# A change to a kernel

A Trainium2 kernel in raw Bass. Each change is traced through the code before it is run; then its result is given, and at the end why.

## The inputs

From the reference program:

~~~python
kernel_name = 'mk_early_fusion_d2_tok_img768_r4_3fa488'
~~~

The reference program's inputs, by name, type and shape:

~~~text
x: float32 [16, 1, 224, 224]
txt: float32 [16, 128, 192]
L0_tok_W: float32 [192, 256]
L0_attn_W_A: float32 [192, 12]
L0_attn_W_V: float32 [192, 192]
L0_attn_W_proj: float32 [192, 192]
L0_attn_b_proj: float32 [192]
L0_ffn_in_weight: float32 [768, 192]
L0_ffn_in_bias: float32 [768]
L0_ffn_out_weight: float32 [768, 192]
L1_attn_sc_token: float32 [1, 196, 192]
L1_attn_W_qkv: float32 [192, 576]
L1_attn_W_proj: float32 [192, 192]
L1_attn_b_proj: float32 [192]
L1_ffn_w_router: float32 [4, 192]
L1_ffn_gamma1: float32 [192]
L1_ffn_beta1: float32 [192]
L1_ffn_w1: float32 [1344, 192]
L1_ffn_b1: float32 [1344]
L1_ffn_w2: float32 [384, 960]
L1_ffn_b2: float32 [384]
~~~

## The kernel

This version passes the check below. Parts that the changes do not touch are left out, as marked.

~~~python
import numpy as np
import concourse.bass as bass
from concourse import mybir
from contextlib import ExitStack
B = 16
IMG, TXT, SC = 196, 128, 196
N = IMG + TXT
C = 192
P, T = 108, 3
KC = 96
KP = 128
H, D = 12, 16
NK1 = N + SC
TK1, KT1 = P, 5
LAST1 = NK1 - (KT1 - 1) * TK1
TK2, KT2 = P, T
FH = 768
FT = FH // 128
E, CAP = 4, N // 2
SCK = (128, C - 128)
PAD = 8 * ((CAP + 7) // 8) - CAP
ROUNDS = (CAP + PAD) // 8
NF = N // 2 + 1
FW = 82
SCALE = float(D) ** -0.5
Q_PARTS = (0, 0, 0, 1, 1, 2)
K_PARTS = (0, 1, 2, 0, 1, 0)
GROUPS = 3
# ... lines 29 to 45 stand in the diff
    "inv_0.1 inv_1.0 inv_1.1 s r proj_0.0 proj_0.1 proj_1 s ln2_0 a",
)
OFF_1 = {"den": -1, "recip": -1, "spread": -1, "norm": -1, "proj4": -1, "ln4": -1, "hx": -1, "t4": -1, "t5": -1,
         "log": -1, "exp": -1, "prob": -1, "prt": -1, "v": 0, "pack2": 0, "hab": 0,
         "t2": 1, "hid": 1, "out": 1, "hc": 1, "ln3": 1, "t3": 1, "qk": 1, "todram": 1, "pack0": 1, "pack1": 1,
         "tok": 2, "hb": 2, "ln1": 2, "t1": 2, "zv": 2, "val": 2, "zs": 2, "zt": 2, "dft": 2, "of": 2, "inv": 2,
         "proj": 2, "ln2_0": 2, "ln2": 1, "xload": 3}
ORDER_2 = (
    "a m m m v_0.0 s m p den m s m pack2 v_0.1 m m s scale0 v_1.0 m scale1",
    "p spread0 s m s m m s s qk0 s spread1 s recip qk1 p r a s s todram qk2",
    "a s",
    "m m m s p s m out_0.0 yload s m m m s a s s norm m m p m out_0.1",
    "out_0.2 m s m out_0.3 s s pack0 a",
    "r p out_1.0 s out_1.1 s s a",
    "fin_0.0 s s m a s s p m",
    "fin_0.1 s s a m s s m fin_1.0 s m s p m m s hold end hid0 hid1 pack1 m m m s tload hid2 p m m",
    "a hid3 r hid4 hid5",
)
OFF_2 = {"den": -1, "recip": -1, "spread": -1, "norm": -1, "fin": -1, "end": -1, "v": 0, "out": 0, "pack2": 0,
         "tload": 0, "hold": -1, "yload": 2, "scale": 1, "qk": 1, "hid": 1, "todram": 1, "pack0": 1, "pack1": 1}
BY_DVE = ("zt", "inv", "proj", "out", "proj4", "log", "prt", "fin", "qk")
BY_ACT = ("tok", "t1", "zv", "val", "dft", "t2", "hid", "t3", "v", "t4", "t5")
def has(i, lo, hi):
    return not isinstance(i, int) or lo <= i <= hi
def stem(name):
    return name.rstrip("0123456789").rstrip("_") if name[:2] != "ln" else name[:3]
def number(name):
    tail = name[len(name.rstrip("0123456789")):]
    return int(tail) if tail else 0
def base(step):
    return step if step in BY_DVE + BY_ACT else stem(step)
class Signal:
    def __init__(self, sem, per, primed=1, first=0):
        self.sem, self.per, self.primed, self.first, self.passed = sem, per, primed, first, 0
    def at(self, i, n):
        return (i + self.primed) * self.per + n
class Ring:
    def __init__(self, name, banks, uses, signal, first):
        self.banks, self.nb, self.side, self.shared = banks, banks.shape[1], 0, ()
        self.start = {use: u for u, (use, _) in enumerate(uses)}
        self.uses = [who for _, who in uses]
# ... lines 87 to 92 left out
    def skip(self, eng, who, i, use):
        u = self.start[use]
        if who == "pe":
# ... lines 96 to 98 left out
            eng.sem_inc(self.full.sem, 1)
        elif self.uses[u] == who:
            s = self.free[who]
            eng.wait_ge(s.sem, s.at(i, self.uses[:u].count(who)))
            eng.sem_inc(s.sem, 1)
# ... lines 104 to 123 left out
    def at(self, i, use):
        return self.banks[:, self.side if self.sharing(i) else self.start[use] % self.nb, :]
# ... lines 126 to 130 left out
class Attention:
    def __init__(self, name, kt, rows, halves, values, order, offsets, lin, mps, signal, first):
# ... lines 133 to 140 left out
        for slot, words in enumerate(order):
# ... lines 142 to 144 left out
            for word in words.split():
                step, _, part = word.partition(".")
                offset = offsets.get(step, offsets.get(base(step)))
# ... lines 148 to 165 left out
                else:
                    self.items.append(("step", step, int(part or 0)))
                    self.parts[step] = int(part or 0) + 1
                    if base(step) in BY_DVE + BY_ACT and not int(part or 0):
                        lin_uses.append((step, "dve" if base(step) in BY_DVE else "act"))
# ... lines 171 to 174 left out
        self.lin_end = sum(kind == "step" and what in self.lin.start and not part for kind, what, part in self.items[:self.end])
# ... lines 176 to 193 left out
    def live(self, item, i):
        kind, what, _ = item
        if kind == "p":
            return False
        if kind == "step":
# ... lines 199 to 202 left out
def build(nc, A):
    fp32, bf16, i32 = mybir.dt.float32, mybir.dt.bfloat16, mybir.dt.int32
    ALU, ACT, AX = mybir.AluOpType, mybir.ActivationFunctionType, mybir.AxisListType
    ctx = ExitStack()
    with ctx:
        def sb(name, shape, dt=fp32):
            return ctx.enter_context(nc.sbuf_tensor(name, shape, dt))
        primed = []
        def signal(name, per=1, prime=1, first=0):
            s = Signal(ctx.enter_context(nc.semaphore(name)), per, prime - first, first)
            if per and prime:
                primed.append(s)
            return s
# ... lines 216 to 219 left out
        b_p0 = sb("b_p0", [P, C])
        w_in = sb("w_in", [KP, 2, FH])
        b_in = sb("b_in", [128, FT])
        w_out = sb("w_out", [128, FT, C])
        w_qkv = sb("w_qkv", [KP, 2, 3 * C])
        w_p1 = sb("w_p1", [128, GROUPS, C])
        b_p1 = sb("b_p1", [P, C])
        w_r = sb("w_r", [KC, 2, E])
        gamma = sb("gamma", [KC, 2])
        beta = sb("beta", [KC, 2])
        w_1 = sb("w_1", [KP, 2, FH + 3 * C])
        w_2 = sb("w_2", [128, FT, C])
        w_2a = sb("w_2a", [128, GROUPS, C])
        b_2 = sb("b_2", [P, 2, C])
        ident = sb("ident", [128, 128])
        identb = sb("identb", [128, 128], bf16)
        dft = sb("dft", [KP, T, 2, 2, FW])
        idft = sb("idft", [KP, 2, 2, N // 2])
        cum = sb("cum", [B * E, B * E])
        cum8 = sb("cum8", [B * E, B * 8])
        dsm = sb("dsm", [P, 36])
        drec = sb("drec", [P, 36])
        bc = sb("bc", [128, GROUPS, N])
        pT = sb("pT", [128, 2, IMG])
        hin = sb("hin", [P, T, C])
        hb = sb("hb", [P, T, C])
        h = sb("h", [P, T, C])
        xn1 = sb("xn1", [P, T, C])
# ... lines 248 to 257 stand in the diff
        nmz = sb("nmz", [H, 1])
        zsum = sb("zsum", [H, 1])
        zrec = sb("zrec", [H, 1])
        zexp = sb("zexp", [H, N])
        vz = sb("vz", [KP, T, C + H])
        vf = sb("vf", [FW, 2, 2, C + H])
        ta = sb("ta", [FW, 2, C])
        of = sb("of", [KP, 2, 2, C])
        aT = sb("aT", [KP, 2, N])
        even = sb("even", [KC, 2, N // 2])
        g = sb("g", [128, FT, N])
        piece = sb("piece", [KP, 3, 3, N], bf16)
        rest = sb("rest", [KP, 3, N])
        qpack = sb("qpack", [KP, H, N], bf16)
        kpack = sb("kpack", [KP, H, NK1], bf16)
        v1 = sb("v1", [KP, KT1, H, 32])
        mxh = sb("mxh", [P, 4, T, 2])
        mx = sb("mx", [P, T, 4])
        mr = sb("mr", [P, T, 4])
        mp = sb("mp", [P, T, 3, 4], bf16)
        mT = sb("mT", [12, N], bf16)
        prob = sb("prob", [128, NP, N])
        av = sb("av", [128, GROUPS, N])
        ha = sb("ha", [P, T, C])
        hc = sb("hc", [P, T, C])
        hab = sb("hab", [P, T, C])
        xna = sb("xna", [P, T, C])
        xn5 = sb("xn5", [P, T, C])
# ... lines 286 to 291 left out
        hx = sb("hx", [P, T, C])
# ... lines 293 to 330 left out
        def item(eng, who, i, att, quad, sums, maxima, rows, step, entry):
# ... lines 332 to 349 left out
            elif kind == "p":
                if isinstance(i, int) and i in PICKED[att is two]:
                    step("p", 0, 0, "p", None, i)
            elif what == "shared":
                if isinstance(i, int) and i == -1:
                    step(what, 0, 0, what, None, i)
            else:
                j = i + att.offsets[what if what in att.offsets else base(what)]
                if has(j, 0, B - 1):
                    step(base(what), number(what), part, what, j, i)
                elif what in att.lin.start and not part:
                    att.lin.skip(eng, who, i, what)
        def iteration(eng, who, i, att, quad, sums, maxima, rows, step):
            for n, entry in enumerate(att.items):
                first, last = (isinstance(i, int) and i == k for k in (att.first_pass, B))
                if not (first and n < att.begin or last and n >= att.end):
                    item(eng, who, i, att, quad, sums, maxima, rows, step, entry)
        def woven(i):
            def held(entry):
                kind, what, _ = entry
                if i == B - 1:
                    return kind == "m" and what[0] == 0 and ("r", 2, 0) not in passed
                return kind == "a" and what == two.kt - 1 and not any(x[1] == "proj4_1" for x in passed)
# ... lines 373 to 381 left out
            return order + [(two, x) for _, x in rest]
# ... lines 383 to 393 left out
                run(i)
                after.get(i, nothing)()
            with eng.Fori(1, PICKED[0][0]) as i:
                run(i)
            after.get(PICKED[0][0] - 1, nothing)()
            for i in range(PICKED[0][0], B - 1):
                run(i)
                after.get(i, nothing)()
        def second_loop(eng, run, after):
            for i in PICKED[1]:
                run(i)
                after.get(i, nothing)()
            with eng.Fori(PICKED[1][-1] + 1, B - 2) as i:
                run(i)
            for i in range(B - 2, B + 1):
                run(i)
        def nothing(*_):
            pass
        def comes_first(att, j):
            return att is two and isinstance(j, int) and j == 0
        loads_first, loads, setup_dve, setup_pe, setup_act, setup_pool, sc_first, sc_rest, sc_mid, sc_pieces, sc_scr, sc_pack = (
            signal(n, 0) for n in ("loads_first", "loads", "setup_dve", "setup_pe", "setup_act", "setup_pool", "sc_first",
                                   "sc_rest", "sc_mid", "sc_pieces", "sc_scr", "sc_pack"))
        x_in = signal("x_in", 48, prime=0)
        hb_ready = signal("hb_ready")
        hab_ready = signal("hab_ready")
        hc_ready = signal("hc_ready")
        ln1_done = signal("ln1_done")
# ... lines 422 to 427 stand in the diff
        even_ready = signal("even_ready", 2)
        lg_ready = signal("lg_ready")
        pe_ready = signal("pe_ready")
        pr_ready = signal("pr_ready")
        hx_ready = signal("hx_ready")
        spilled = signal("spilled", 48)
        picks_in = signal("picks_in", 0)
        picked = signal("picked", 0)
        picks_out = signal("picks_out", 0)
        pick_sums = signal("pick_sums", 0)
        pick_step = signal("pick_step", 0)
        moe_in = signal("moe_in", 96)
        tail_in = signal("tail_in", 32)
        yT_ready = signal("yT_ready", 2)
        fin_ready = signal("fin_ready")
        stored = signal("stored", 16)
# ... lines 444 to 450 stand in the diff
        LOADS = [
            (w_in, A["w_in"]), (b_in, A["b_in"]), (w_qkv, A["w_qkv"]), (w_out, A["w_out"]),
            (w_r, A["w_r"]), (gamma, A["gamma"]), (beta, A["beta"]), (w_p1, A["w_p1"]), (w_1, A["w_1"]),
            (cum, A["cum"]), (cum8, A["cum8"])]
        HALF = B * E // 2
        NFIRST, NLOAD = len(FIRST) + 1, len(LOADS) + 7
        w_2s = prob[:, 0:6, 0:C]
        w_2as = prob[:, 6:9, 0:C]
        def tiles2(bank):
            return bank.rearrange("p (t c) -> p t c", t=2)[:, :, 0:C]
        @block.sync
        def _(sp):
            for s in primed:
                sp.sem_inc(s.sem, s.at(s.first, 0) + s.passed)
            for dst, src in FIRST:
                sp.dma_start(dst.ap(), src).then_inc(loads_first.sem, 16)
            sp.dma_start(b_p0[:, :], A["b_p0"].partition_broadcast(P)).then_inc(loads_first.sem, 16)
            for dst, src in LOADS[:4]:
                sp.dma_start(dst.ap(), src).then_inc(loads.sem, 16)
            sp.dma_start(xS[0:KC, :, N:NK1], A["sc"]).then_inc(loads.sem, 16)
            for dst, src in LOADS[4:]:
                sp.dma_start(dst.ap(), src).then_inc(loads.sem, 16)
            sp.dma_start(w_2[:, :, :], A["w_2"][:, 0]).then_inc(loads.sem, 16)
            sp.dma_start(w_2s, A["w_2"][:, 1]).then_inc(loads.sem, 16)
            sp.dma_start(w_2a[:, :, :], A["w_2a"][0]).then_inc(loads.sem, 16)
            sp.dma_start(w_2as, A["w_2a"][1]).then_inc(loads.sem, 16)
            sp.dma_start(b_p1[:, :], A["b_p1"].partition_broadcast(P)).then_inc(loads.sem, 16)
            sp.dma_start(b_2[:, :, :], A["b_2"].partition_broadcast(P)).then_inc(loads.sem, 16)
            def shared_keys():
                sp.wait_ge(setup_pool.sem, MEMSETS_POOL)
# ... lines 481 to 502 left out
            def pack(att, j, q):
                sp.wait_ge(att.scr_in.sem, att.scr_in.at(j, 128))
                sp.sem_inc(gate_sp.sem)
# ... lines 506 to 514 left out
            def denominators(att, name, k, j):
                if name == "den":
# ... lines 517 to 527 left out
                else:
# ... lines 529 to 532 left out
                    for hd in range(4):
                        sp.dma_start(bc[32 * hd:32 * hd + D, :, :], rec_d[hd].partition_broadcast(D)).then_inc(att.bc_in.sem, 16)
            def first_step(name, k, c, what, j, i):
# ... lines 536 to 539 left out
                elif name in ("den", "spread"):
# ... lines 541 to 543 left out
                elif name == "hx":
                    sp.wait_ge(hx_ready.sem, hx_ready.at(j, 1))
                    sp.dma_start(hx_d[j], hx[:, :, :]).then_inc(spilled.sem, 16)
                elif name == "prt":
                    front.emptied(sp, i, "prt")
                    sp.sem_inc(gate_sp.sem)
                    sp.dma_start(pr_d[bass.ds(j * E, E), :], prT[:, :]).then_inc(spilled.sem, 16)
                elif name == "t5" and k == 1:
                    front.emptied(sp, i, "t5_1")
# ... lines 553 to 570 left out
            def second_step(name, k, c, what, j, i):
# ... lines 572 to 575 left out
                elif name == "todram":
                    to_dram(two, j)
                elif name in ("den", "spread"):
                    denominators(two, name, k, j)
                elif name == "pack":
                    pack(two, j, k)
                elif name == "end":
                    sp.wait_ge(fin_ready.sem, fin_ready.at(j, 1))
                    sp.dma_start(A["out"][j].rearrange("(t p) c -> p t c", p=P), fin[:, :, :]).then_inc(stored.sem, 16)
                elif name == "tload":
                    sp.wait_ge(fin_ready.sem, fin_ready.at(j - 1, 1))
                    sp.dma_start(gm8[:, :, :], gm_d[:, :, bass.ds(j * 8, 8)]).then_inc(tail_in.sem, 16)
                    sp.dma_start(hxb[:, :, :], hx_d[j]).then_inc(tail_in.sem, 16)
            none = (nothing,) * 4
            first_loop(sp, lambda i: iteration(sp, "sp", i, one, *none, first_step),
                       {PICKED[0][0] - 1: lambda: fetch_picks(0), PICKED[0][-1]: begin_second})
            turn(sp, lambda i, x: item(sp, "sp", i, one, *none, first_step, x), lambda i, x: item(sp, "sp", i, two, *none, second_step, x))
            fetch_picks(1)
            second_loop(sp, lambda i: iteration(sp, "sp", i, two, *none, second_step), {PICKED[1][-1]: lambda: store_picks(1)})
            sp.wait_ge(stored.sem, stored.at(B - 1, 16))
        @block.gpsimd
        def _(pool):
            def load_x(j):
                pool.dma_start(pT[:, :, :], A["x"][j]).then_inc(x_in.sem, 16)
                pool.dma_start(hin[IMG - P:P, 1, :], A["txt"][j, 0:2 * P - IMG, :]).then_inc(x_in.sem, 16)
                pool.dma_start(hin[:, 2, :], A["txt"][j, 2 * P - IMG:TXT, :]).then_inc(x_in.sem, 16)
            load_x(0)
            for n, (x, value) in enumerate(((of[64:KP, :, :, :], 0.0), (xS[KC:KP, :, :], 0.0), (v1[:, :, :, :], 0.0),
# ... lines 604 to 610 stand in the diff
            pool.wait_ge(setup_pool.sem, MEMSETS_POOL)
            def shared_pieces():
                for m, p in enumerate(SCK):
                    pool.wait_ge(sc_rest.sem, m + 1)
                    nc.gpsimd.tensor_copy(piece[0:p, m, 1, 0:SC], rest[0:p, m, 0:SC]).then_inc(sc_mid.sem, 1)
                    pool.wait_ge(sc_mid.sem, m + 1)
                    nc.gpsimd.tensor_tensor(piece[0:p, m, 2, 0:SC], rest[0:p, m, 0:SC], piece[0:p, m, 1, 0:SC],
                                            ALU.subtract).then_inc(sc_pieces.sem, 1)
            def both_layers():
                pool.wait_ge(loads.sem, 16 * NLOAD)
                nc.gpsimd.tensor_tensor(w_2[:, :, :], w_2[:, :, :], w_2s, ALU.add).then_inc(setup_pool.sem, 1)
                nc.gpsimd.tensor_tensor(w_2a[:, :, :], w_2a[:, :, :], w_2as, ALU.add).then_inc(setup_pool.sem, 1)
                nc.gpsimd.tensor_tensor(b_2[:, 0], b_2[:, 0], b_2[:, 1], ALU.add).then_inc(setup_pool.sem, 1)
                pool.wait_ge(setup_pool.sem, SETUP_POOL - 1)
                nc.gpsimd.memset(prob[KC:KP, :, :], 0.0).then_inc(setup_pool.sem, 1)
                pool.wait_ge(setup_pool.sem, SETUP_POOL)
            def parts(att, ring, j, i, m):
                ring.emptied(pool, i, f"qk{m}")
                pool.wait_ge(att.scr_in.sem, att.scr_in.at(j, 0))
                if comes_first(att, j):
                    pool.wait_ge(one.scr_in.sem, one.scr_in.at(B - 1, 128))
                pool.sem_inc(gate_pool.sem)
                nc.gpsimd.tensor_copy(piece[:, m, 1, :], rest[:, m, :]).then_inc(att.second.sem, 1)
# ... lines 634 to 643 stand in the diff
                    pool.wait_ge(hb_ready.sem, hb_ready.at(j - 1, 1))
                    pool.sem_inc(gate_pool.sem)
                    load_x(j)
                elif name == "hx":
                    pool.wait_ge(ln4_done.sem, ln4_done.at(j, 1))
                    pool.wait_ge(spilled.sem, spilled.at(j, 0))
                    nc.gpsimd.tensor_tensor(hx[:, :, :], ha[:, :, :], xna[:, :, :], ALU.add).then_inc(hx_ready.sem, 1)
                elif name == "hab":
                    front.emptied(pool, i, "proj4_1")
                    pool.wait_ge(hc_ready.sem, hc_ready.at(j, 1))
                    for t in range(T):
                        done = nc.gpsimd.tensor_tensor(hab[:, t, :], hc[:, t, :], b_p1[:, :], ALU.add)
                    done.then_inc(hab_ready.sem, 1)
                elif name == "hc":
                    front.emptied(pool, i, "out_1")
                    pool.wait_ge(hab_ready.sem, hab_ready.at(j - 1, 1))
                    pool.sem_inc(gate_pool.sem)
                    nc.gpsimd.tensor_copy(hc[:, :, :], h[:, :, :]).then_inc(hc_ready.sem, 1)
                elif name == "hb":
                    if isinstance(i, int) and i == -2:
                        pool.wait_ge(loads_first.sem, 16 * NFIRST)
                    else:
                        front.emptied(pool, i - 1, "proj_1")
                    front.emptied(pool, i, "tok")
                    pool.wait_ge(x_in.sem, x_in.at(j, 48))
                    for t in range(T):
                        done = nc.gpsimd.tensor_tensor(hb[:, t, :], hin[:, t, :], b_p0[:, :], ALU.add)
                    done.then_inc(hb_ready.sem, 1)
                elif name == "qk":
                    parts(one, front, j, i, k)
            def second_step(name, k, c, what, j, i):
                if name == "qk":
                    parts(two, moe, j, i, k)
                elif name == "hold":
# ... lines 678 to 681 left out
                    pool.sem_inc(gate_pool.sem)
# ... lines 683 to 689 left out
        def _(act):
            def shared_keys():
# ... lines 692 to 694 left out
                act.wait_ge(setup_pool.sem, MEMSETS_POOL)
# ... lines 696 to 699 left out
            def transposed(ring, i, what, dst, k):
                ring.filled(act, i, what)
                nc.scalar.copy(dst[0:KC, k, 0:N], ring.at(i, what)[0:KC, 0:N]).then_inc(ring.free["act"].sem, 1)
# ... lines 703 to 723 left out
            def by_two(ring, i, what, k, dst):
                tiles = slice(0, 2) if k == 0 else slice(2, 3)
                ring.filled(act, i, what)
                nc.scalar.copy(dst[0:P, tiles, 0:C], tiles2(ring.at(i, what))[0:P, 0:2 - k]).then_inc(ring.free["act"].sem, 1)
            def first_step(name, k, c, what, j, i):
# ... lines 729 to 733 left out
                if name == "tok":
# ... lines 735 to 737 left out
                    nc.scalar.copy(hin[:, 0, :], b[0:P, 0, :])
                    nc.scalar.copy(hin[0:IMG - P, 1, :], b[0:IMG - P, 1, :]).then_inc(front.free["act"].sem, 1)
# ... lines 740 to 751 left out
                elif name == "zv":
                    act.wait_ge(nmz_ready.sem, nmz_ready.at(j, 1))
                    nc.scalar.activation(zexp[:, :], front.at(i, "zv")[0:H, 0:N], ACT.Exp, bias=nmz[:, 0:1],
# ... lines 755 to 767 left out
                elif name == "exp":
# ... lines 769 to 787 left out
            def quad(att, i, n):
                if att is one and isinstance(i, int) and i == 0 and n == 0:
                    act.wait_ge(setup_pool.sem, SETUP_POOL)
# ... lines 791 to 797 left out
            def sums(att, j, i, slot):
                if slot % att.kt == att.kt - 1:
                    q = slot // att.kt
                    act.wait_ge(att.summed.sem, att.summed.at(j, 4 * (slot + 1)))
                    if q == 0 and att is one:
                        att.lin.emptied(act, i, "proj4_1")
                    elif q == 0:
                        act.wait_ge(att.normed.sem, att.normed.at(i - 1, 1))
                        if comes_first(att, j):
                            front.emptied(act, B, "proj4_1")
# ... lines 808 to 815 left out
                act.dma_start(qpack[6 * D:6 * D + 3, 4 * q:4 * q + 4, :], mT[:, :]).then_inc(att.rows_in.sem, 16)
            first_loop(act, lambda i: iteration(act, "act", i, one, quad, sums, nothing, rows, first_step),
                       {-2: lambda: act.wait_ge(loads.sem, 16 * NLOAD)})
            turn(act, lambda i, x: item(act, "act", i, one, quad, sums, nothing, rows, first_step, x),
                 lambda i, x: item(act, "act", i, two, quad, sums, nothing, rows, second_step, x))
            second_loop(act, lambda i: iteration(act, "act", i, two, quad, sums, nothing, rows, second_step), {})
        @block.vector
        def _(dve):
            for x in (xT1[KC:KP, :, :], aT[KC:KP, :, :], vz[KC:KP, :, :], xT2[KC:KP, :, :], qpack[KC:KP, :, :], cntb[:, :, :],
                      selall[:, :], gateall[:, :], work[:, :]):
                nc.vector.memset(x, 0.0).then_inc(setup_dve.sem, 1)
            dve.wait_ge(setup_dve.sem, SETUP_DVE - 1)
            def shared_keys():
                dve.wait_ge(loads_first.sem, 16 * NFIRST)
                nc.vector.tensor_copy(identb[:, :], ident[:, :]).then_inc(setup_dve.sem, 1)
                for m, p in enumerate(SCK):
                    dve.wait_ge(sc_first.sem, m + 1)
                    nc.vector.tensor_tensor(rest[0:p, m, 0:SC], mps[0:p, m, 0:SC], piece[0:p, m, 0, 0:SC],
                                            ALU.subtract).then_inc(sc_rest.sem, 1)
            links = [0]
            def link(ins):
                links[0] += 1
                ins.then_inc(dve_link.sem, 1)
                dve.wait_ge(dve_link.sem, links[0])
            def restart():
                links[0] = 0
                dve.sem_clear(dve_link.sem)
            def statistics(src):
# ... lines 844 to 879 stand in the diff
                nc.vector.tensor_tensor(dst[:, t, :], tiles2(ring.at(i, what))[0:P, 0:2 - k, :], add[:, t, :],
                                        ALU.add).then_inc(ring.free["dve"].sem, 1)
            def rests(att, ring, j, i, what, m):
                ring.filled(dve, i, what)
                dve.wait_ge(att.first.sem, att.first.at(j, m + 1))
                if att is one and isinstance(j, int) and j == 0:
                    dve.wait_ge(sc_pieces.sem, 2)
                if comes_first(att, j):
                    dve.wait_ge(one.third.sem, one.third.at(B - 1, 3))
                dve.wait_ge(att.third.sem, att.third.at(j - 1, m + 1))
                nc.vector.tensor_tensor(rest[:, m, :], ring.at(i, what)[:, 0:N], piece[:, m, 0, :],
                                        ALU.subtract).then_inc(ring.free["dve"].sem, 1)
            def invert(att, j):
                dve.wait_ge(att.den_in.sem, att.den_in.at(j, 16))
                dve.wait_ge(att.rec_out.sem, att.rec_out.at(j - 1, 16))
                if comes_first(att, j):
                    dve.wait_ge(one.rec_out.sem, one.rec_out.at(B - 1, 16))
                nc.vector.reciprocal(drec[:, :], dsm[:, :]).then_inc(att.inverted.sem, 1)
            def normalise(att, j, nav):
                dve.wait_ge(att.bc_in.sem, att.bc_in.at(j, 64))
                for x, q0, q1 in nav:
                    done = nc.vector.tensor_tensor(x, av[:, q0:q1, :], bc[:, q0:q1, :], ALU.mult)
                done.then_inc(att.normed.sem, 1)
            turns = [0, 0]
            def pick(k):
                half = slice(HALF * k, HALF * (k + 1))
                at, turns[k] = turns[k], turns[k] + 1
                if at == 0:
                    dve.wait_ge(picks_in.sem, 16 * (k + 1))
                    nc.vector.memset(work[half, N:], 2.0)
                    nc.vector.tensor_copy(work[half, 0:N], pall[half, :]).then_inc(pick_step.sem, 1)
                if at >= 2 * ROUNDS:
                    return
                dve.wait_ge(pick_step.sem, (2 * ROUNDS + 1) * k + at + 1)
                if at % 2 == 0:
                    nc.vector.max(top8[half, :], work[half, :]).then_inc(pick_step.sem, 1)
                else:
                    nc.vector.match_replace(work[half, :], top8[half, :], work[half, :], -1.0).then_inc(pick_step.sem, 1)
            def first_step(name, k, c, what, j, i):
                free = front.free["dve"].sem
                if name == "shared":
                    shared_keys()
                    return
                if c != one.parts[what] - 1:
                    return
                if name == "p":
                    pick(0)
                elif name == "ln1":
# ... lines 928 to 942 stand in the diff
                                            negate=True).then_inc(nmz_ready.sem, 1)
                elif name == "zs":
                    front.emptied(dve, i, "zv")
                    link(nc.vector.reciprocal(zrec[:, :], zsum[:, :]))
                    nc.vector.tensor_scalar(zexp[:, :], zexp[:, :], zrec[:, 0:1], 1.0 / N, ALU.mult,
                                            ALU.mult).then_inc(zs_ready.sem, 1)
                elif name == "zt":
                    front.filled(dve, i, "zt")
                    nc.vector.tensor_copy(vz[0:P, :, C:C + H], front.at(i, "zt")[0:P, 0:T * H]
                                          .rearrange("p (t h) -> p t h", t=T)).then_inc(free, 1)
                elif name == "of":
                    front.emptied(dve, i, "dft_1")
                    def times(dst, part, other):
                        return nc.vector.tensor_tensor(
                            dst.rearrange("p f (h d) -> p f h d", d=D),
                            vf[:, part, :, 0:C].rearrange("p f (h d) -> p f h d", d=D),
                            vf[:, other, :, C:C + H].rearrange("p f (h a) -> p f h a", a=1).broadcast_to([FW, 2, H, D]),
                            ALU.mult)
                    times(of[0:FW, 0], 0, 0)
                    times(of[0:FW, 1], 1, 0)
                    link(times(ta[:, :, :], 1, 1))
                    link(nc.vector.tensor_tensor(of[0:FW, 0], of[0:FW, 0], ta[:, :, :], ALU.add))
                    link(times(ta[:, :, :], 0, 1))
                    nc.vector.tensor_tensor(of[0:FW, 1], of[0:FW, 1], ta[:, :, :], ALU.subtract).then_inc(of_ready.sem, 1)
                elif name == "inv":
                    front.filled(dve, i, what)
                    dve.wait_ge(even_ready.sem, even_ready.at(j, k + 1))
                    odd = front.at(i, what)[0:KC, 256:256 + N // 2]
                    nc.vector.tensor_tensor(aT[0:KC, k, 0:N // 2], even[:, k, :], odd, ALU.add)
                    nc.vector.tensor_tensor(aT[0:KC, k, N // 2:N], even[:, k, :], odd, ALU.subtract).then_inc(free, 1)
                elif name == "proj":
                    if k == 0:
                        dve.wait_ge(hb_ready.sem, hb_ready.at(j, 1))
                        dve.wait_ge(hc_ready.sem, hc_ready.at(j - 1, 1))
                    residual(front, i, what, k, h, hb)
                elif name == "out":
                    residual(front, i, what, k, h, h)
                elif name == "qk":
                    rests(one, front, j, i, what, k)
                elif name == "recip":
                    invert(one, j)
                elif name == "norm":
                    normalise(one, j, [(av[:, :, :], 0, 3)])
                elif name == "proj4":
                    if k == 0:
                        dve.wait_ge(hab_ready.sem, hab_ready.at(j, 1))
                        dve.wait_ge(hx_ready.sem, hx_ready.at(j, 0))
                    residual(front, i, what, k, ha, hab)
                elif name == "ln4":
                    if k == 0:
# ... lines 993 to 1008 stand in the diff
                    link(nc.vector.tensor_reduce(lmx[:, :], lgp, AX.X, ALU.max))
                    for t in range(T):
                        done = nc.vector.tensor_scalar(lg[:, t, :], lgp[:, t, :], lmx[:, t:t + 1], None, ALU.subtract)
                    done.then_inc(free, 1)
                    front.emptied(dve, i, "log")
                    nc.vector.tensor_copy(nta[:, :], lmx[:, :]).then_inc(lg_ready.sem, 1)
                elif name == "prob":
                    dve.wait_ge(pe_ready.sem, pe_ready.at(j, 1))
                    link(nc.vector.tensor_reduce(lmx[:, :], pr[:, :, :], AX.X, ALU.add))
                    link(nc.vector.reciprocal(nta[:, :], lmx[:, :]))
                    for t in range(T):
                        done = nc.vector.tensor_scalar(pr[:, t, :], pr[:, t, :], nta[:, t:t + 1], None, ALU.mult)
                    done.then_inc(pr_ready.sem, 1)
                elif name == "prt":
                    front.filled(dve, i, "prt")
                    dve.wait_ge(spilled.sem, spilled.at(j, 0))
                    nc.vector.tensor_copy(prT[:, :], front.at(i, "prt")[0:E, 0:N]).then_inc(free, 1)
            def counts_out(k):
                half, cols = slice(HALF * k, HALF * (k + 1)), slice(B * 4 * k, B * 4 * (k + 1))
                assert turns[k] >= 2 * ROUNDS
                dve.wait_ge(pick_step.sem, (2 * ROUNDS + 1) * (k + 1))
                nc.vector.tensor_scalar(selall[half, :], work[half, 0:N], 0.0, None, ALU.is_lt).then_inc(picked.sem, 1)
                dve.wait_ge(picked.sem, 4 * k + 1)
                nc.vector.tensor_tensor(gateall[half, :], selall[half, :], pall[half, :], ALU.mult).then_inc(picked.sem, 1)
                dve.wait_ge(pick_sums.sem, 2 * k + 1)
                nc.vector.tensor_copy(cntall[half, :], lin[half, 0, 0:N]).then_inc(picked.sem, 1)
                dve.wait_ge(pick_sums.sem, 2 * k + 2)
                nc.vector.tensor_copy(gmall[:, :, cols], lin[0:P, 1, 0:T * B * 8].rearrange("p (t k) -> p t k", t=T)[:, :, cols]
                                      ).then_inc(picked.sem, 1)
            def maxima(att, i, q, n):
# ... lines 1039 to 1046 left out
                src = [mxh[:, :, :, s].rearrange("p h t -> p t h") for s in range(2)]
                if att.halves == 2:
                    link(nc.vector.tensor_tensor(mx[:, :, :], src[0], src[1], ALU.min))
                else:
                    link(nc.vector.tensor_copy(mx[:, :, :], src[0]))
                link(nc.vector.tensor_copy(mp[:, :, 0, :], mx[:, :, :]))
                link(nc.vector.tensor_tensor(mr[:, :, :], mx[:, :, :], mp[:, :, 0, :], ALU.subtract))
                link(nc.vector.tensor_copy(mp[:, :, 1, :], mr[:, :, :]))
                nc.vector.tensor_tensor(mp[:, :, 2, :], mr[:, :, :], mp[:, :, 1, :], ALU.subtract).then_inc(att.maxed.sem, 1)
            def second_step(name, k, c, what, j, i):
# ... lines 1057 to 1060 left out
                elif name == "scale":
                    dve.wait_ge(moe_in.sem, moe_in.at(j, 96))
                    moe.filled(dve, i, "v_1")
                    nc.vector.tensor_tensor(yT[:, k, :], yB[:, k, :], cntb[:, k, :], ALU.mult).then_inc(yT_ready.sem, 1)
                elif name == "qk":
                    rests(two, moe, j, i, what, k)
                elif name == "out":
# ... lines 1068 to 1070 left out
                    for t in range(2 - k):
                        done = nc.vector.tensor_tensor(acc[:, 2 * k + t, :], tiles2(moe.at(i, what))[0:P, t, :], b_2[:, 0, :], ALU.add)
# ... lines 1073 to 1076 left out
                elif name == "recip":
# ... lines 1078 to 1081 left out
                elif name == "end":
# ... lines 1083 to 1085 left out
                    link(nc.vector.tensor_tensor(
                        fin[:, :, :].rearrange("p t (k c) -> p (t k) c", k=8), acc2[:, :, :].rearrange("p t (k c) -> p (t k) c", k=8),
                        gm8[:, :, :].rearrange("p t (k a) -> p (t k) a", a=1).broadcast_to([P, T * 8, C // 8]), ALU.mult))
                    nc.vector.tensor_tensor(fin[:, :, :], fin[:, :, :], hxb[:, :, :], ALU.add).then_inc(fin_ready.sem, 1)
# ... lines 1090 to 1100 left out
        def _(pe):
            mm = nc.tensor.matmul
            pe.wait_ge(loads_first.sem, 16 * NFIRST)
            pe.wait_ge(setup_dve.sem, SETUP_DVE - 1)
            pe.wait_ge(setup_pool.sem, 1)
            def weights_in():
                pe.wait_ge(loads.sem, 16 * NLOAD)
                pe.wait_ge(setup_pool.sem, MEMSETS_POOL)
# ... lines 1109 to 1119 left out
            def shared_in():
                pe.wait_ge(setup_dve.sem, SETUP_DVE)
# ... lines 1122 to 1124 left out
            def transposes(ring, i, what, k, src):
                b = ring.bank(pe, i, what)
                for t in range(T):
                    done = nc.tensor.transpose(b[0:KC, t * P:(t + 1) * P],
                                               src[:, t, k * KC:(k + 1) * KC], ident[0:P, 0:P])
# ... lines 1130 to 1150 left out
            def quad(att, i, n):
# ... lines 1152 to 1154 left out
                if n == 0 and att is one and isinstance(i, int) and i == 0:
                    pe.wait_ge(setup_pool.sem, SETUP_POOL)
# ... lines 1157 to 1163 left out
            def sums(att, j, i, slot):
                kt = att.kt
                q, k = divmod(slot, kt)
                if slot == 0:
                    att.lin.emptied(pe, i, "v_1")
# ... lines 1169 to 1192 left out
            def rows(att, i, q):
                bank = att.mps.bank(pe, i, ("r", q))
                pe.wait_ge(att.maxed.sem, att.maxed.at(att.batch(i, q), q + 1))
                pe.sem_inc(gate_pe.sem)
# ... lines 1197 to 1202 left out
            def first_step(name, k, c, what, j, i):
# ... lines 1204 to 1217 left out
                elif name == "t1":
                    pe.wait_ge(ln1_done.sem, ln1_done.at(j, 1))
                    transposes(front, i, what, k, xn1)
                elif name == "zv":
                    front.emptied(pe, i, "t1_1")
# ... lines 1223 to 1226 left out
                elif name == "val":
                    front.emptied(pe, i, "t1_1")
                    by_token(front, i, what, 2 * k + c, *pair(xT1, w_v0), P, last)
                elif name == "zt":
                    b = front.bank(pe, i, what)
                    pe.wait_ge(zs_ready.sem, zs_ready.at(j, 1))
                    pe.sem_inc(gate_pe.sem)
# ... lines 1234 to 1256 left out
                elif name == "t2":
                    pe.wait_ge(ln2_done.sem, ln2_done.at(j, 1))
                    transposes(front, i, what, k, xn2)
# ... lines 1260 to 1266 left out
                elif name == "t3":
                    pe.wait_ge(ln3_done.sem, ln3_done.at(j, 1))
                    transposes(front, i, what, k, xn3)
# ... lines 1270 to 1279 left out
                elif name == "t4":
                    pe.wait_ge(ln4_done.sem, ln4_done.at(j, 1))
                    transposes(front, i, what, k, xna)
# ... lines 1283 to 1296 left out
                elif name == "t5":
                    pe.wait_ge(ln4_done.sem, ln4_done.at(j, 2))
                    transposes(front, i, what, k, xn5)
# ... lines 1300 to 1405 left out
~~~

## The check

Each version is built for the chip and then run in the instruction-level simulator with its race detector on. The run must end, and the outputs must be finite and agree with the reference within bounds. A version can fail by a data race, a semaphore race, a deadlock, NaN or inf, wrong values, a read of memory that it has not written, or a refusal by the build. The simulator fills memory that was never written with NaN and refuses most reads of bytes that still belong to an earlier tile. The race detector takes semaphore waits and drains, with what follows from them, as order. Queue order serves between TensorE's matmuls and transposes, except in the row-tile case below; on another engine it does not order a compute instruction's write after an earlier compute instruction's read, whatever the distance. It also counts as data races, when nothing orders them, two engines on one PSUM bank and 32-partition quadrant, reads included; two matmuls from different row tiles of one tiling mode into one bank and quadrant; and two Pool instructions in which different Q7 cores both read or both write the same 16 partitions, the cores being counted from each operand's start partition. A wait on an engine's compute instruction covers its earlier compute instructions. Most reads of SBUF or PSUM bytes last written under another tensor's name are refused, padding included.

## Change 1, to the kernel above

~~~diff
--- before.py
+++ after.py
@@ -29,17 +29,17 @@
 NP = 12
 EPS4, EPS5 = 1e-5, 1e-6
 ORDER_1 = (
-    "a ln2_1 m m m s v_0.0 s ln2_2 ln2_3 s s m v_0.1 m s m p v_1.0 s recip s",
+    "a ln2_1 m m m s v_0.0 s ln2_3 s s m v_0.1 m s m p v_1.0 s recip s",
     "t2_0 m a m s t2_1 m m s",
     "m s a s m hid0 m hid1 pack2",
     "m hid2 shared hid3 s m s m hid4 m m p norm a m",
     "hid5 m m s s m proj4_0.0 m den m proj4_0.1 s spread0 spread1 proj4_1 s s ln4_0 a s hx ln4_1 r ln4_2 s",
     "out_0.0 m m out_0.1 a m p out_0.2 m ln4_3 out_0.3 m out_1.0 m out_1.1",
     "s m s ln3_0 tok.0 s tok.1 m m m s hab t4_0 t4_1 ln3_1 s m hb m a m log m s t5_0",
-    "exp p m ln3_2 s s ln3_3 t5_1 s m m s a",
+    "exp p m s s ln3_3 t5_1 s m m s a",
     "s prob m t3_0 hc m s t3_1 m a ln1_0 m qk0 m m qk1 s m s qk2 s s ln1_1 p r",
     "s todram s prt a s s",
-    "a s t1_0 t1_1 s s ln1_2 ln1_3 zv s",
+    "a s t1_0 t1_1 s s ln1_3 zv s",
     "val_0.0 zs val_0.1 s val_1 pack0 zt s m m m dft_0.0 m m xload p pack1 m a m s m m dft_0.1 m s m m dft_1.0 m m",
     "m dft_1.1 s m of s a s",
     "s m s m m a s inv_0.0 s m m p s m s m m s",
@@ -248,10 +248,10 @@
         xn2 = sb("xn2", [P, T, C])
         xn3 = sb("xn3", [P, T, C])
         st = sb("st", [P, T, 6])
-        mv = sb("mv", [P, T, 2])
-        var = sb("var", [P, 2 * T])
-        rs = sb("rs", [P, 2 * T])
-        nt = sb("nt", [P, 2 * T])
+        mean = [sb(f"mean{n}", [P, T, 2]) for n in range(4)]
+        root = [sb(f"root{n}", [P, 2, T]) for n in range(4)]
+        vars4 = sb("vars4", [P, 4, 2, T])
+        minus_half = sb("minus_half", [P, 2, T])
         xT1 = sb("xT1", [KP, 2, N])
         xT2 = sb("xT2", [KP, 2, N])
         xS = sb("xS", [KP, 2, NK1])
@@ -422,6 +422,9 @@
         ln2_done = signal("ln2_done")
         ln3_done = signal("ln3_done")
         ln4_done = signal("ln4_done", 2)
+        spread_known = [signal(f"ln{n + 1}_spread") for n in range(4)]
+        root_known = [signal(f"ln{n + 1}_root") for n in range(4)]
+        vars_known = [signal(f"ln{n + 1}_vars", 2 if n == 3 else 1) for n in range(4)]
         nmz_ready = signal("nmz_ready")
         zs_ready = signal("zs_ready")
         of_ready = signal("of_ready")
@@ -444,7 +447,7 @@
         held = signal("held")
         dve_link = signal("dve_link", 0)
         gate_pe, gate_pool, gate_sp = signal("gate_pe", 0), signal("gate_pool", 0), signal("gate_sp", 0)
-        MEMSETS_POOL, SETUP_POOL, SETUP_DVE = 10, 14, 10
+        MEMSETS_POOL, SETUP_POOL, SETUP_DVE = 11, 15, 10
         block = ctx.enter_context(nc.Block())
         FIRST = [(w_tok, A["w_tok"]), (ident, A["ident"]), (w_a, A["w_a"]), (w_v0, A["w_v0"]), (dft, A["dft"]),
                  (idft, A["idft"]), (w_p0, A["w_p0"])]
@@ -604,7 +607,7 @@
                                             (kpack[KC:KP, :, :], 0.0), (yA[KC:KP, :, :], 0.0),
                                             (v1[:, 0:KT1 - 1, :, D:D + 1], 1.0), (v1[0:LAST1, KT1 - 1, :, D:D + 1], 1.0),
                                             (kpack[6 * D:6 * D + 3, :, :], 1.0), (yA[KC:KC + 1, :, :], 1.0),
-                                            (bc[:, :, :], 1.0))):
+                                            (bc[:, :, :], 1.0), (minus_half[:, :, :], -0.5))):
                 if n:
                     pool.wait_ge(setup_pool.sem, n)
                 nc.gpsimd.memset(x, value).then_inc(setup_pool.sem, 1)
@@ -634,10 +637,24 @@
                 pool.wait_ge(att.second.sem, att.second.at(j, m + 1))
                 nc.gpsimd.tensor_tensor(piece[:, m, 2, :], rest[:, m, :], piece[:, m, 1, :],
                                         ALU.subtract).then_inc(att.third.sem, 1)
+            def reciprocal_roots(n, j):
+                pool.wait_ge(spread_known[n].sem, spread_known[n].at(j, 1))
+                pool.sem_inc(gate_pool.sem)
+                nc.gpsimd.tensor_scalar(vars4[:, n, 0], mean[n][:, :, 1], EPS4, None, ALU.add).then_inc(vars_known[n].sem, 1)
+                if n == 3:
+                    nc.gpsimd.tensor_scalar(vars4[:, n, 1], mean[n][:, :, 1], 1.0 + EPS5, EPS4 * EPS5, ALU.mult,
+                                            ALU.add).then_inc(vars_known[n].sem, 1)
+                w = 2 if n == 3 else 1
+                pool.wait_ge(vars_known[n].sem, vars_known[n].at(j, w))
+                nc.gpsimd.tensor_tensor(root[n][:, 0:w, :], vars4[:, n, 0:w, :], minus_half[:, 0:w, :],
+                                        ALU.pow).then_inc(root_known[n].sem, 1)
             def first_step(name, k, c, what, j, i):
                 if name == "shared":
                     shared_pieces()
                     both_layers()
+                elif name in ("ln1", "ln2", "ln3", "ln4"):
+                    if k == 1:
+                        reciprocal_roots(number(name) - 1, j)
                 elif name == "xload":
                     front.filled(pool, i, "tok")
                     pool.wait_ge(ln1_done.sem, ln1_done.at(j - 1, 1))
@@ -844,36 +861,23 @@
                 for t in range(T):
                     done = nc.vector.bn_stats(st[:, t, :], src[:, t, :])
                 link(done)
-            def newton(w, times):
-                for _ in range(times):
-                    link(nc.vector.tensor_tensor(nt[:, 0:w], rs[:, 0:w], rs[:, 0:w], ALU.mult))
-                    link(nc.vector.scalar_tensor_tensor(nt[:, 0:w], nt[:, 0:w], -0.5, var[:, 0:w], ALU.mult, ALU.mult))
-                    link(nc.vector.scalar_tensor_tensor(rs[:, 0:w], nt[:, 0:w], 1.5, rs[:, 0:w], ALU.add, ALU.mult))
-            def variances(w):
+            def variances(n):
                 for t in range(T):
-                    done = nc.vector.bn_aggr(mv[:, t, :], st[:, t, :])
-                link(done)
-                done = nc.vector.tensor_scalar(var[:, 0:T], mv[:, :, 1], EPS4, None, ALU.add)
-                if w > T:
-                    done = nc.vector.tensor_scalar(var[:, T:2 * T], mv[:, :, 1], 1.0 + EPS5, EPS4 * EPS5, ALU.mult, ALU.add)
-                link(done)
-                link(nc.vector.tensor_scalar(rs[:, 0:w].bitcast(i32), var[:, 0:w].bitcast(i32), -0.5, 1597463007.0,
-                                             ALU.mult, ALU.add))
-            def normalised(src, dst, scales):
+                    done = nc.vector.bn_aggr(mean[n][:, t, :], st[:, t, :])
+                done.then_inc(spread_known[n].sem, 1)
+            def normalised(src, dst, n, scales):
                 for t in range(T):
-                    done = nc.vector.tensor_scalar(dst[:, t, :], src[:, t, :], mv[:, t, 0:1], scales[:, t:t + 1],
+                    done = nc.vector.tensor_scalar(dst[:, t, :], src[:, t, :], mean[n][:, t, 0:1], scales[:, t:t + 1],
                                                    ALU.subtract, ALU.mult)
                 return done
-            def layernorm(step, src, dst, signals):
+            def layernorm(step, j, n, src, dst, signals):
                 if step == 0:
                     statistics(src)
                 elif step == 1:
-                    variances(T)
-                    newton(T, 1)
-                elif step == 2:
-                    newton(T, 2)
+                    variances(n)
                 else:
-                    normalised(src, dst, rs).then_inc(signals.sem, 1)
+                    dve.wait_ge(root_known[n].sem, root_known[n].at(j, 1))
+                    normalised(src, dst, n, root[n][:, 0]).then_inc(signals.sem, 1)
             def residual(ring, i, what, k, dst, add):
                 ring.filled(dve, i, what)
                 t = slice(0, 2) if k == 0 else slice(2, 3)
@@ -928,15 +932,15 @@
                     if k == 0:
                         front.emptied(dve, i, "tok")
                         dve.wait_ge(x_in.sem, x_in.at(j, 48))
-                    layernorm(k, hin, xn1, ln1_done)
+                    layernorm(k, j, 0, hin, xn1, ln1_done)
                 elif name == "ln2":
                     if k == 0:
                         front.emptied(dve, i, "proj_1")
-                    layernorm(k, h, xn2, ln2_done)
+                    layernorm(k, j, 1, h, xn2, ln2_done)
                 elif name == "ln3":
                     if k == 0:
                         front.emptied(dve, i, "out_1")
-                    layernorm(k, h, xn3, ln3_done)
+                    layernorm(k, j, 2, h, xn3, ln3_done)
                 elif name == "zv":
                     front.filled(dve, i, "zv")
                     nc.vector.tensor_reduce(nmz[:, 0:1], front.at(i, "zv")[0:H, 0:N], AX.X, ALU.max,
@@ -993,16 +997,13 @@
                         front.emptied(dve, i, "proj4_1")
                         statistics(ha)
                     elif k == 1:
-                        variances(2 * T)
-                        newton(2 * T, 1)
+                        variances(3)
                     elif k == 2:
-                        newton(2 * T, 2)
-                        normalised(ha, xna, rs).then_inc(ln4_done.sem, 1)
+                        dve.wait_ge(root_known[3].sem, root_known[3].at(j, 1))
+                        normalised(ha, xna, 3, root[3][:, 0]).then_inc(ln4_done.sem, 1)
                     else:
-                        link(nc.vector.tensor_tensor(nt[:, 0:T], rs[:, 0:T], var[:, 0:T], ALU.mult))
-                        link(nc.vector.tensor_tensor(nt[:, 0:T], nt[:, 0:T], rs[:, 0:T], ALU.mult))
-                        link(nc.vector.tensor_tensor(nt[:, 0:T], nt[:, 0:T], rs[:, T:2 * T], ALU.mult))
-                        normalised(ha, xn5, nt).then_inc(ln4_done.sem, 1)
+                        dve.wait_ge(root_known[3].sem, root_known[3].at(j, 1))
+                        normalised(ha, xn5, 3, root[3][:, 1]).then_inc(ln4_done.sem, 1)
                 elif name == "log":
                     front.filled(dve, i, "log")
                     lgp = front.at(i, "log")[0:P, 0:T * E].rearrange("p (t e) -> p t e", t=T)
~~~

### Trace

1. The diff, hunk by hunk.
 - ORDER_1: `ln2_2`, `ln3_2` and `ln1_2` go; `ln4_0` to `ln4_3` stay where they were.
 - Buffers: `mv`, `var`, `rs`, `nt` go. `mean[0..3]` [P,T,2], `root[0..3]` [P,2,T], `vars4` [P,4,2,T] and `minus_half` [P,2,T] come, all fp32.
 - Signals: 12 new ones, `spread_known`, `root_known`, `vars_known`, four each; the fourth `vars_known` has per 2.
 - Constants: MEMSETS_POOL 10 to 11, SETUP_POOL 14 to 15.
 - Pool setup: one more memset, `minus_half` to -0.5.
 - Pool steps: `reciprocal_roots(n, j)` runs at k == 1 of ln1 to ln4.
 - DVE: `newton` goes; `variances` ends in an increment of `spread_known`; `normalised` reads `mean[n]` and `root[n]`.
 - DVE ln1, ln2, ln3: new arguments j and n.
 - DVE ln4: k == 2 and k == 3 wait for `root_known[3]`.

2. Step names. `number("ln1_1")` strips to "ln1_" and gives 1; `base("ln1_1")` gives "ln1". Pool therefore enters `elif name in ("ln1", ...)` with k = 1, and `number("ln4") - 1` = 3. With k == 2 removed from ln1 to ln3, k == 3 falls in the `else` of `layernorm`. Names close.

3. Buffers. New bytes per partition: mean 4*24 = 96, root 4*24 = 96, vars4 96, minus_half 24, in all 312 against 96 removed. The growth is small. The total of semaphores cannot be formed from the printed lines.

4. Counts of the setup. The memset list is of, xS, v1 (3), kpack, yA (5), v1 twice (7), kpack, yA (9), bc (10), minus_half (11). This is MEMSETS_POOL = 11. `both_layers` adds w_2, w_2a, b_2 and prob: 15 = SETUP_POOL, with the wait at SETUP_POOL - 1 = 14 before the last. Pool waits for 11 before any step, so `minus_half` is written and complete before its first read.

5. Signal values. `signal` gives primed = 1, and SP adds `s.at(s.first, 0)` = per. For `spread_known[n]` the value starts at 1, the last `bn_aggr` of j = 0 makes it 2, and `at(0, 1)` = 2. At j = 15 the target is 17, after 16 increments. For `vars_known[3]` the start is 2, two increments make 4, and `at(0, 2)` = 4. `root_known` goes as `spread_known`. These agree.

6. Is `pow` sound in value and form? Operands are [P,w,T] fp32 in SBUF from partition 0 for output and both inputs, so the same Q7 cores serve the same partitions. The Trainium skill does not say which ALU operations GpSimd takes; nothing printed refuses one. The value is (var + EPS4)^-0.5 in slot 0. Slot 1 is (var*(1+EPS5) + EPS4*EPS5)^-0.5, which is the factor of a layer norm on a layer norm: v/(v+e4) + e5, times (v+e4), is v(1+e5) + e4*e5. The old code multiplied rs1 by rs0*var0*rs0, about 1, so the target is equal. Both arguments of the power are positive for a nonnegative variance.

7. Does the lost `link` after `bn_aggr` leave `st` open to the next `bn_stats`? The order of DVE steps is ln2_1, ln2_3, ln4_0, ln4_1, ln4_2, ln4_3, ln3_0, ln3_1, ln3_3, ln1_0, ln1_1, ln1_3, ln2_0. Between each `bn_aggr` and the next `statistics` stands `dve.wait_ge(root_known[n].sem, ...)`, which follows Pool's wait on `spread_known[n]`, put on the last `bn_aggr`. The read of `st` is therefore complete. The same wait orders `mean[n]` before `normalised`.

8. Overwrites one batch later. `bn_aggr` of j writes `mean[n]` after `link(done)` in `statistics`, which covers `normalised` of j-1; Pool's read of `mean[n]` at j-1 is covered by the wait for `root_known[n].at(j-1, 1)`. Pool's write of `vars4[:, n]` at j follows `spread_known[n].at(j, 1)`, which lies behind DVE's wait for the previous power. `root[n]` is rewritten behind that same signal, which covers DVE's earlier reads. On Pool itself, `vars_known` stands between the writes of `vars4` and the power, the wait the Trainium skill's GPSIMD page asks for where cores differ. No race is found here.

9. Pool now produces something DVE waits for, so Pool's place in the item order matters. Does any Pool step ahead of an `lnX_1` wait for a result of that same layer norm? The slots are walked.
 - ln2_1 opens slot 0 (offset 1); its `spread_known` needs ln2_0, which ended the previous iteration.
 - ln3: Pool has `hab` in slot 6 (needs `proj4_1` emptied and `hc_ready`), then ln3_1, then `hb`. None of these waits for ln3.
 - ln1: `hc` and qk0 to qk2 stand before ln1_1 in slot 8. The qk steps need DVE's `rests`, which the list puts before ln1_1 too. `xload` waits for `ln1_done.at(j - 1, 1)` in slot 11, after ln1_3; with offset 3 against 2 it is the same batch, and Pool's ln1_1 is long past.
 - ln4: slot 4 reads `ln4_0 a s hx ln4_1 r ln4_2 s`. Here `hx` stands before `ln4_1`.

10. That last place by hand. OFF_1 gives `"hx": -1` and `"ln4": -1`, so both steps have j = i - 1. At i = 1 both have j = 0 and pass `has(j, 0, B - 1)`. Pool's queue takes `hx` first:
 `pool.wait_ge(ln4_done.sem, ln4_done.at(j, 1))`.
 `ln4_done` has per 2, so the target is (0+1)*2 + 1 = 3. It starts at 2. The only increments are in DVE's ln4_2 and ln4_3. DVE's ln4_2 begins with `dve.wait_ge(root_known[3].sem, root_known[3].at(j, 1))`, target 2, start 1. The only increment of `root_known[3]` is the power in `reciprocal_roots(3, 0)`, run by Pool at `ln4_1`, which is behind `hx` in Pool's stream.

11. Can anything release the circle? DVE passes ln4_0 and ln4_1 and raises `spread_known[3]` to 2, but Pool is held at `hx` and does not read it. DVE's ln4_3 lies behind the held ln4_2 and waits for the same root. The priming of `ln4_done` is 2, one short of 3, so the first batch gets no credit. The previous code had no Pool work at ln4_1: DVE computed `rs` alone, and Pool could stand at `hx` at no cost. Lines 142 to 174, which build `self.items`, are partly left out; the printed `self.items.append(("step", step, int(part or 0)))` stands in a walk over `order` and `words.split()`, and `iteration` walks `att.items` in order. Nothing printed moves `hx` behind `ln4_1`.

12. Weighing. Arithmetic, counts, first writes and overwrites close. The cycle is Pool `hx` (waits for `ln4_done` of batch 0), DVE ln4_2 (waits for `root_known[3]` of batch 0), Pool ln4_1 (behind `hx`). It does not depend on timing and is met in iteration i = 1. A refusal over `pow` or the semaphore total stays a small residue without support in the printed lines. The forecast is a deadlock.

Verdict before the run: it deadlocks (chance of passing: 4 in 100).

### Result

The version deadlocked.

~~~text
DeadlockException: Deadlock detected!
simulate(): machine quiescent with 22 timeline(s) still parked — deadlock:
  Core 0: DVE waits for PL, PL waits for DVE.
  The program has branches, so an instruction said to be still to come may never run.
  Core 0: DVE is stuck at I-7683 (TensorScalarPtr, kernel.py:870): ln4_root (Sem175) is 1 and must be >= 2. PL I-1557 (TensorTensor, kernel.py:649) would add 1, but comes 7 instructions after I-1545, where PL is stuck; 8 more instructions would add to it.
  Core 0: PL is stuck at I-1545 (RegisterAlu, just before kernel.py:667): ln4_done (Sem167) is 2 and must be >= 3. DVE I-7685 (TensorScalarPtr, k
~~~

## Trying a fix

Step 10 found this: the message has DVE at `ln4_root` 1, needing 2, and Pool at `ln4_done` 2, needing 3, then is cut. A repair must queue Pool's power before its `hx` wait; swapping the two words in `ORDER_1` does so without altering DVE's order.

~~~diff
--- before.py
+++ after.py
@@ -34,5 +34,5 @@
     "m s a s m hid0 m hid1 pack2",
     "m hid2 shared hid3 s m s m hid4 m m p norm a m",
-    "hid5 m m s s m proj4_0.0 m den m proj4_0.1 s spread0 spread1 proj4_1 s s ln4_0 a s hx ln4_1 r ln4_2 s",
+    "hid5 m m s s m proj4_0.0 m den m proj4_0.1 s spread0 spread1 proj4_1 s s ln4_0 a s ln4_1 hx r ln4_2 s",
     "out_0.0 m m out_0.1 a m p out_0.2 m ln4_3 out_0.3 m out_1.0 m out_1.1",
     "s m s ln3_0 tok.0 s tok.1 m m m s hab t4_0 t4_1 ln3_1 s m hb m a m log m s t5_0",
~~~

Pool now raises `root_known[3]` before it stands at `hx`, so DVE can reach `ln4_2` and raise `ln4_done` to 3. No signal count or buffer changes, and the other printed layer norms have no such wait ahead of their `reciprocal_roots`. What remains is a fault hidden by the early stop: a race over `mean`, `root` or `st`, a value from `pow`, or an effect in the left-out weaving. None is visible, so a pass is likely. Chance of passing: 88 in 100.

The patched version passed the check.

The run confirms that the new order ends the circle, and that no second fault shows in the simulator; the patched version was not run on a chip. The patch cures the fault with no added wait, and every part of the change stays. The `hx` addition could not start before the power in any case. The printed lines show no other place to mend.

## Why change 1 failed

The rule comes from the code: each engine walks `att.items` in order, so a wait blocks everything behind it in that engine's stream. The old place of `hx` was safe because DVE computed `rs` alone and `ln4_1` gave Pool no work. A chip would hang too: the Trainium skill's page on debugging hangs names unsatisfiable semaphore waits as a cause.

The trace in hindsight. The forecast was right, and by the real cause. Steps 10 and 11 decided it, and both hold. Step 11 leaned on partly left-out lines for the building of `self.items`; the message confirms that the printed order holds there. The patched version, which differs in one order line, settles the doubts over `pow` on Pool and over the number of semaphores for the build and the simulator. It settles nothing about `pow` on a chip.

To carry over. When part of a computation moves to another engine, check in that engine's own item order that no earlier step waits for a result that depends on a run of the moved part still behind that step; a step placed early because that engine had no work there may close a circle.
